# A change to a kernel

A Trainium2 kernel in Tile for eight cores. Each change is traced through the code before it is run; then its result is given, and at the end why.

## The inputs

From the reference program:

~~~python
kernel_name = 'mk_seq_preln_d1_jaxref_r4_11a00e'
~~~

The reference program's inputs, by name, type and shape, before any split over the cores:

~~~text
L0_attn_x: bfloat16 [2, 2048, 1024]
L0_attn_Wq_d: bfloat16 [1024, 12]
L0_attn_bq_d: bfloat16 [12]
L0_attn_W_qk: bfloat16 [12, 128]
L0_attn_b_qk: bfloat16 [128]
L0_attn_Wkv_d: bfloat16 [1024, 4]
L0_attn_bkv_d: bfloat16 [4]
L0_attn_Wv_u: bfloat16 [4, 1024]
L0_attn_bv_u: bfloat16 [1024]
L0_attn_Wo: bfloat16 [1024, 1024]
L0_attn_bo: bfloat16 [1024]
L0_ffn_lora_A: bfloat16 [8, 16, 1024]
L0_ffn_lora_B: bfloat16 [8, 1024, 16]
L0_ffn_W: bfloat16 [1024, 1024]
L0_ffn_bias: bfloat16 [1024]
L0_ffn_lora_weights: bfloat16 [8]
~~~

## The kernel

This version passes the check below.

~~~python
from contextlib import ExitStack
import numpy as np
import ml_dtypes
import concourse.bass as bass
from concourse import mybir
F32 = mybir.dt.float32
BF = mybir.dt.bfloat16
I16 = mybir.dt.int16
I32 = mybir.dt.int32
AF = mybir.ActivationFunctionType
OP = mybir.AluOpType
AX = mybir.AxisListType
ALPHA, GAMMA, FIT = 0.50390625, 0.25, 0.7535041
SAFE_SCORE = 70.0
ALL = [list(range(8))]
CORES = ("core_a", "core_b", "hbm")
bf = ml_dtypes.bfloat16
def input_shard_spec():
    return {
        "L0_attn_x": ("core_a", ("core_b", "hbm"), None),
        "L0_ffn_W": (None, CORES),
        "L0_ffn_lora_A": (None, None, CORES),
    }
def _constants():
    shift = round(-128.0 * np.log2(FIT) * 4) / 4
    c1 = np.zeros((128, 428), np.float32)
    c1[:, 0:128] = np.eye(128)
    selk = c1[0:5, 128:256]
    for j in range(4):
        for l in range(4):
            selk[1 + l, 32 * j + l] = 0.5 if j < 3 else 64.0
        selk[0, 32 * j + 4] = 1.0 if j < 3 else 184.0
    selk[0, 96 + 5] = 16256.0
    selk[0, 96 + 6] = 0.6640625
    selk[0, 96 + 7] = shift
    for l in range(4):
        c1[l, 256 + l] = 2.0
    c1[4, 260:288] = 1.0
    for g in range(1, 4):
        c1[0:13, 300 + 32 * g : 313 + 32 * g] = np.eye(13)
    c1 = c1.astype(bf)
    f = np.zeros((128, 5), np.float32)
    f[:, 0] = 1.0
    f[96:100, 0] = 1.0 / np.log(2.0)
    for h in range(4):
        f[32 * h : 32 * h + 32, 1 + h] = 1.0
    c1[:, 288:298] = f.view(np.uint16).view(bf)
    wqc = np.zeros((128, 8, 4, 32), np.float32)
    for g in range(1, 4):
        wqc[32 * g + 12, :, :, 5] = 1.0
        wqc[32 * g + 12, :, :, 7] = 1.0
    pair = np.tile(np.eye(64, dtype=np.float32) / 1024, (2, 2))
    return c1, wqc.reshape(128, 1024).astype(bf), pair
def kernel(tc, ins, outs):
    nc = tc.nc
    PE, ACT, DVE, POOL = nc.tensor, nc.scalar, nc.vector, nc.gpsimd
    c1_np, wqc_np, pair_np = _constants()
    c_1 = nc.inline_tensor(c1_np, name="c_1")
    c_wq = nc.inline_tensor(wqc_np, name="c_wq")
    c_pair = nc.inline_tensor(pair_np, name="c_pair")
    x_d = ins["L0_attn_x"].rearrange("a s d -> (a s) d")
    out_d = outs[0].rearrange("b s d -> (b s) d").rearrange("(c t p) (h f) -> t h p c f", c=8, t=8, p=64, h=2)
    with ExitStack() as es:
        cp = es.enter_context(tc.tile_pool(name="const", bufs=1))
        wk = es.enter_context(tc.tile_pool(name="work", bufs=2))
        ps = es.enter_context(tc.tile_pool(name="ps", bufs=1, space=bass.MemoryType.PSUM))
        es.enter_context(tc.manual_schedule())
        def bank(tag, dt=F32, n=1, bufs=1):
            w = 512 * n * (1 if dt == F32 else 2)
            return ps.tile([128, w], dt, tag=tag, bufs=bufs, name="ps" + tag)
        def psA(dt=F32):
            return bank("A", dt, 2, 2)
        def psD(dt=F32):
            return bank("D", dt, 1, 2)
        def psV(dt=F32):
            return bank("V", dt)
        def psE(dt=F32):
            return bank("E", dt)
        ACT.preload_act_table_set("natural_log_exp_and_others")
        bsel = nc.tensor.partition_id() // 4
        x_sb = [cp.tile([128, 1024], BF, name=f"x{t}") for t in range(4)]
        c1 = cp.tile([128, 428], BF, name="c1")
        ident = c1[:, 0:128]
        selk = c1[0:5, 128:256]
        selv = c1[0:32, 256:288]
        repl = c1[0:13, 300:428]
        qsc = c1[:, 288:290].bitcast(F32)
        maskb = c1[:, 290:298].bitcast(F32)
        wd = cp.tile([128, 8, 18], BF, name="wd")
        bd = cp.tile([128, 17], BF, name="bd")
        wqk = cp.tile([13, 128], BF, name="wqk")
        wq = cp.tile([128, 8, 4, 32], BF, name="wq")
        POOL.memset(wd[:, :, 12:13], 0.0)
        POOL.memset(wd[:, :, 17:18], 1.0 / 1024)
        POOL.memset(bd[:, 12:13], 1.0)
        nc.sync.dma_start(out=x_sb[0][:], in_=x_d[0:128, :])
        ACT.dma_start(out=c1[:], in_=c_1[:, :])
        ACT.dma_start(out=wd[:, :, 0:12], in_=ins["L0_attn_Wq_d"].rearrange("(p c) n -> p c n", p=128))
        ACT.dma_start(out=wd[:, :, 13:17], in_=ins["L0_attn_Wkv_d"].rearrange("(p c) n -> p c n", p=128))
        nc.sync.dma_start(out=x_sb[1][:], in_=x_d[128:256, :])
        nc.sync.dma_start(out=x_sb[2][:], in_=x_d[256:384, :])
        nc.sync.dma_start(out=x_sb[3][:], in_=x_d[384:512, :])
        nc.sync.dma_start(out=bd[:, 0:12], in_=ins["L0_attn_bq_d"][None, :].broadcast_to([128, 12]))
        nc.sync.dma_start(out=bd[:, 13:17], in_=ins["L0_attn_bkv_d"][None, :].broadcast_to([128, 4]))
        nc.sync.dma_start(out=wqk[0:12, :], in_=ins["L0_attn_W_qk"][:, :])
        nc.sync.dma_start(out=wqk[12:13, :], in_=ins["L0_attn_b_qk"][None, :])
        nc.sync.dma_start(out=wq[:].rearrange("k h j r -> k (h j r)"), in_=c_wq[:, :])
        eps = cp.tile([128, 1], F32, name="eps")
        POOL.memset(eps[:], 1e-5)
        onesd = cp.tile([128, 128], BF, name="onesd")
        POOL.memset(onesd[:], 1.0 / 1024)
        wdc = cp.tile([128, 8, 18], BF, name="wdc")
        POOL.memset(wdc[:, :, 17:18], 1.0 / 1024)
        cb = cp.tile([128, 4, 128], BF, name="cb")
        POOL.memset(cb[:], 0.0)
        ones = cp.tile([128, 128], BF, name="ones")
        POOL.memset(ones[:], 1.0)
        ss = cp.tile([128, 4], F32, name="ss")
        junk = cp.tile([128, 1024], BF, name="junk")
        xT = [wk.tile([128, 8, 128], BF, name="xT", tag="P", bufs=13) for t in range(4)]
        pm = psE()
        cps = psV()
        def down(t):
            for c in range(8):
                PE.matmul(cps[:, t * 32 : t * 32 + 18], xT[t][:, c, :], wdc[:, c, :], start=(c == 0), stop=(c == 7))
        for t in range(4):
            tr = (psD, psD, psA, psA)[t](BF)
            xv = x_sb[t][:].rearrange("p (k c) -> p c k", c=8)
            for c in range(8):
                PE.transpose(tr[:, c * 128 : (c + 1) * 128], xv[:, c, :], ident)
            if t == 0:
                for c in range(8):
                    PE.matmul(pm[:, 0:17], onesd[:], wd[:, c, 0:17], start=(c == 0), stop=(c == 7))
            ACT.activation(junk[:], x_sb[t][:], AF.Square, accum_out=ss[:, t : t + 1])
            DVE.tensor_copy(xT[t][:].rearrange("p c t -> p (c t)"), tr[:, 0:1024])
            if t == 0:
                DVE.tensor_tensor(wdc[:, :, 0:17], wd[:, :, 0:17],
                                  pm[:, None, 0:17].broadcast_to([128, 8, 17]), OP.subtract)
            if t == 2:
                PE.matmul(pm[:, 128:256], repl, wqk[:], start=True, stop=True, skip_group_check=True)
                for a in range(2):
                    DVE.tensor_copy(wq[:, a * 4 : a * 4 + 4, :, 0:4],
                                    pm[:, 128:256].rearrange("k (a j b l) -> k a b j l", a=2, j=4, b=4)[:, a])
            if t >= 1:
                down(t - 1)
        down(3)
        wsq = cp.tile([13, 128], BF, name="wsq")
        POOL.tensor_tensor(wsq[:], wqk[:], wqk[:], OP.mult)
        cv = cps[:, 0:128].rearrange("p (t n) -> p t n", t=4)
        mm = cp.tile([128, 4], F32, name="mm")
        mu = cp.tile([128, 4], F32, name="mu")
        var = cp.tile([128, 4], F32, name="var")
        r1 = cp.tile([128, 4], F32, name="r1")
        cf = cp.tile([128, 4, 17], F32, name="cf")
        DVE.tensor_copy(mu[:], cv[:, :, 17])
        DVE.tensor_tensor(mm[:], mu[:], mu[:], OP.mult)
        DVE.scalar_tensor_tensor(var[:], ss[:], 1.0 / 1024, mm[:], OP.mult, OP.subtract)
        ACT.activation(r1[:], var[:], AF.Ln, bias=eps[:])
        ACT.activation(r1[:], r1[:], AF.Exp, scale=-0.5)
        DVE.tensor_tensor(cf[:], cv[:, :, 0:17], r1[:, :, None].broadcast_to([128, 4, 17]), OP.mult)
        DVE.tensor_tensor(cb[:, :, 0:5], cf[:, :, 12:17], bd[:, None, 12:17].broadcast_to([128, 4, 5]), OP.add)
        DVE.tensor_tensor(cb[:, :, 32:128].rearrange("p t (g n) -> p t g n", g=3)[:, :, :, 0:13],
                          cf[:, :, None, 0:13].broadcast_to([128, 4, 3, 13]),
                          bd[:, None, None, 0:13].broadcast_to([128, 4, 3, 13]), OP.add)
        pq = psD(BF)
        for t in range(4):
            PE.transpose(pq[:, t * 128 : (t + 1) * 128], cb[:, t, :], ident)
        cq = cp.tile([128, 512], BF, name="cq")
        DVE.tensor_copy(cq[:], pq[:, 0:512])
        kall = cp.tile([5, 8, 512], BF, name="kall")
        with tc.collective(replica_groups=ALL, shared_outs=[kall[:]], sems=1) as cc:
            (recv,) = cc.sems
            cc.remote_dma_broadcast_einops(kall[:], cq[0:5, :], remote_sem=recv, repeat="R p f -> S p R f")
            cc.wait_inc(recv, 16, acquire=[kall[:]])
        qf = cp.tile([128, 8, 512], BF, name="qf")
        def q_mm(dsts):
            for hb in range(8):
                for g, (tt, dst) in enumerate(dsts):
                    r = slice(32 + 32 * g, 45 + 32 * g)
                    PE.matmul(dst[:, hb * 64 : (hb + 1) * 64], wq[r, hb, :, :].rearrange("k j r -> k (j r)"),
                              cq[r, tt * 64 : (tt + 1) * 64], start=(hb == 0), stop=(hb == 7), skip_group_check=True)
        qa, qb = psA(), psA()
        qd, qd2, qe, qv_ = psD(), psD(), psE(), psV()
        q_mm([(0, qa[:, 0:512]), (1, qa[:, 512:1024]), (4, qd)])
        ACT.activation(qf[:, 0:2, :].rearrange("p a f -> p (a f)"), qa[:], AF.Copy, scale=qsc)
        DVE.tensor_scalar(qf[:, 4, :], qd[:], qsc, None, OP.mult)
        sqc = cp.tile([128, 4, 45], F32, name="sqc")
        nr = cp.tile([128, 2, 4], F32, name="nr")
        nrm = cp.tile([128, 2], BF, name="nrm")
        DVE.tensor_tensor(sqc[:], cb[:, :, 0:45], cb[:, :, 0:45], OP.mult)
        DVE.tensor_reduce(nr[:, 0, :], sqc[:, :, 32:45], AX.X, OP.add)
        DVE.tensor_reduce(nr[:, 1, :], sqc[:, :, 1:5], AX.X, OP.add)
        DVE.tensor_reduce(nrm[:], nr[:], AX.X, OP.max)
        q_mm([(2, qb[:, 0:512]), (3, qb[:, 512:1024]), (5, qd2)])
        PE.matmul(qe[0:1, 0:128], ones[0:13, 0:1], wsq[:], start=True, stop=True)
        for s in range(2):
            PE.matmul(qe[0:1, 128 + s * 128 : 256 + s * 128], nrm[:, s : s + 1], ident, start=True, stop=True)
        ACT.activation(qf[:, 2:4, :].rearrange("p a f -> p (a f)"), qb[:], AF.Copy, scale=qsc)
        sm = cp.tile([1, 8], F32, name="sm")
        wn = cp.tile([1, 32], F32, name="wn")
        DVE.tensor_reduce(sm[:, 0:2], qe[0:1, 128:384].rearrange("p (s f) -> p s f", s=2), AX.X, OP.max)
        kn = cp.tile([1, 2], BF, name="kn")
        DVE.tensor_copy(kn[:], sm[:, 1:2].broadcast_to([1, 2]))
        knall = cp.tile([1, 8, 2], BF, name="knall")
        with tc.collective(replica_groups=ALL, shared_outs=[knall[:]], sems=1) as cc:
            (recv2,) = cc.sems
            cc.remote_dma_broadcast_einops(knall[:], kn[:], remote_sem=recv2, repeat="R p f -> S p R f")
            cc.wait_inc(recv2, 16, acquire=[knall[:]])
        DVE.tensor_reduce(wn[:], qe[0:1, 0:128].rearrange("p (h l) -> p h l", l=4), AX.X, OP.add)
        DVE.tensor_reduce(sm[:, 2:3], wn[:], AX.X, OP.max)
        DVE.tensor_tensor(sm[:, 3:4], sm[:, 2:3], sm[:, 0:1], OP.mult)
        DVE.tensor_scalar(qf[:, 5, :], qd2[:], qsc, None, OP.mult)
        kf = cp.tile([128, 2048], BF, name="kf")
        ka, kb = psA(), psA()
        for g in range(4):
            dst = (ka, kb)[g // 2][:, (g % 2) * 512 : (g % 2) * 512 + 512]
            PE.matmul(dst, selk, kall[:, bass.ds(bsel * 4 + g, 1), :], start=True, stop=True)
            if g % 2 == 0:
                ACT.copy(kf[:, g * 512 : (g + 1) * 512], dst)
            else:
                DVE.tensor_copy(kf[:, g * 512 : (g + 1) * 512], dst)
        qe2 = psE()
        q_mm([(6, qe2), (7, qv_)])
        DVE.tensor_scalar(qf[:, 6, :], qe2[:], qsc, None, OP.mult)
        ACT.activation(qf[:, 7, :], qv_[:], AF.Copy, scale=qsc)
        flag = cp.tile([1, 1], I32, name="flag")
        DVE.tensor_reduce(sm[:, 4:5], knall[:].rearrange("p r f -> p (r f)"), AX.X, OP.max)
        DVE.tensor_scalar(flag[:], sm[:, 4:5], sm[:, 3:4], 4.0 * SAFE_SCORE * SAFE_SCORE, OP.mult, OP.is_gt)
        need = nc.values_load(flag[:], min_val=0, max_val=1)
        with tc.If(need):
            qall = qf[:].rearrange("p a f -> p (a f)")
            with tc.For_i(0, 64) as i:
                qs = wk.tile([128, 64], BF, name="qs")
                DVE.tensor_copy(qs[:], qall[:, bass.ds(i * 64, 64)])
                mx = wk.tile([64, 4, 4], F32, name="mx")
                for j in range(4):
                    rows = slice(32 * j, 32 * j + 4)
                    for g in range(2):
                        pa = psA()
                        for s in range(2):
                            PE.matmul(pa[0:64, s * 512 : (s + 1) * 512], qs[rows, :],
                                      kf[rows, (2 * g + s) * 512 : (2 * g + s + 1) * 512], start=True, stop=True)
                        DVE.tensor_reduce(mx[:, j, g : g + 1], pa[0:64, :], AX.X, OP.max)
                    DVE.tensor_tensor(mx[:, j, 2:3], mx[:, j, 0:1], mx[:, j, 1:2], OP.max)
                z4 = wk.tile([64, 128], BF, name="z4")
                DVE.memset(z4[:], 0.0)
                DVE.tensor_scalar(z4[:, 4:128:32], mx[:, :, 2], -1.0, None, OP.mult)
                DVE.tensor_scalar(z4[:, 100:101], mx[:, 3, 2:3], -np.log(2.0) / 128, None, OP.mult)
                DVE.tensor_copy(z4[:, 102:103], z4[:, 100:101])
                pd = psD()
                PE.matmul(pd[:, 0:64], z4[:], ident[0:64, 0:64], start=True, stop=True)
                DVE.tensor_tensor(qall[:, bass.ds(i * 64, 64)], qs[:], pd[:, 0:64], OP.add)
        v_act = cp.tile([128, 16, 32], BF, name="v_act")
        v_al = cp.tile([128, 16, 32], BF, name="v_al")
        v_ga = cp.tile([128, 16, 32], BF, name="v_ga")
        def v_feat():
            pv = psE()
            for c in range(16):
                PE.matmul(pv[:, c * 32 : (c + 1) * 32], kf[0:32, c * 128 : (c + 1) * 128], selv,
                          start=(c == 0), stop=(c == 15), skip_group_check=True)
            DVE.tensor_copy(v_act[:].rearrange("p c l -> p (c l)"), pv[:])
            DVE.tensor_scalar(v_al[:], v_act[:], ALPHA, None, OP.mult)
            DVE.tensor_scalar(v_ga[:], v_act[:], GAMMA, None, OP.mult)
        w_sb = cp.tile([128, 8, 128], BF, name="w_sb")
        a_sb = cp.tile([128, 128], BF, name="a_sb")
        coefb = cp.tile([128, 1], BF, name="coefb")
        b_sb = cp.tile([128, 8, 128], BF, name="b_sb")
        wo_sb = cp.tile([128, 8, 1024], BF, name="wo_sb")
        wv_sb = cp.tile([4, 1024], BF, name="wv_sb")
        bv_sb = cp.tile([128, 8], BF, name="bv_sb")
        bo_sb = cp.tile([1, 1024], BF, name="bo_sb")
        fb = cp.tile([128, 512], BF, name="fb")
        x2 = cp.tile([128, 8, 512], BF, name="x2")
        pair = cp.tile([128, 128], F32, name="pair")
        POOL.tensor_copy(w_sb[0:1, 0, 0:1], knall[0:1, 0, 0:1])
        nc.sync.dma_start(out=w_sb[:], in_=ins["L0_ffn_W"].rearrange("(c p) d -> p c d", p=128))
        nc.sync.dma_start(out=a_sb[:], in_=ins["L0_ffn_lora_A"].rearrange("n r d -> (n r) d"))
        nc.sync.dma_start(out=coefb[:], in_=ins["L0_ffn_lora_weights"][:, None].broadcast_to([8, 16]))
        nc.sync.dma_start(out=b_sb[:], in_=ins["L0_ffn_lora_B"].rearrange("n (p c) r -> p n (c r)", p=128))
        nc.sync.dma_start(out=wv_sb[:], in_=ins["L0_attn_Wv_u"][:, :])
        nc.sync.dma_start(out=wo_sb[:], in_=ins["L0_attn_Wo"].rearrange("(c p) d -> p c d", p=128))
        nc.sync.dma_start(out=bv_sb[:], in_=ins["L0_attn_bv_u"].rearrange("(c p) -> p c", p=128))
        nc.sync.dma_start(out=bo_sb[:], in_=ins["L0_attn_bo"][None, :])
        nc.sync.dma_start(out=pair[:], in_=c_pair[:, :])
        nc.sync.dma_start(out=fb[:], in_=ins["L0_ffn_bias"].rearrange("(h f) -> h f", h=2)[:, None, :].broadcast_to([2, 64, 512]))
        x_h = x_d.rearrange("(t p) (h f) -> h p t f", p=64, h=2)
        for h in range(2):
            nc.sync.dma_start(out=x2[h * 64 : h * 64 + 64], in_=x_h[h])
        bt = cp.tile([128, 1024], BF, name="bt")
        a_s = cp.tile([128, 128], BF, name="a_s")
        wsh = cp.tile([128, 1024], BF, name="wsh")
        weff = cp.tile([128, 8, 1024], BF, name="weff")
        wcomb = cp.tile([128, 1024], BF, name="wcomb")
        brow = cp.tile([1, 1024], BF, name="brow")
        hold = {}
        def w_bt():
            coef = cp.tile([128, 1], F32, name="coef")
            POOL.tensor_scalar(coef[:], coefb[:], 2.0, None, OP.mult)
            POOL.tensor_scalar(a_s[:], a_sb[:], coef[:], None, OP.mult)
            p = psE(BF)
            for c in range(8):
                PE.transpose(p[:, c * 128 : (c + 1) * 128], b2[:, c, :, :].rearrange("p n r -> p (n r)"), ident)
            DVE.tensor_copy(bt[:].rearrange("k (p c) -> k c p", c=8), p[:].rearrange("k (c p) -> k c p", c=8))
        def w_eff(h):
            p = psE()
            for q in range(4):
                PE.matmul(p[:, q * 128 : (q + 1) * 128], w_sb[:, h * 4 + q, :], ident, start=(q == 0), stop=False,
                          skip_group_check=True)
            PE.matmul(p[:], a_s[:], bt[:, h * 512 : (h + 1) * 512], start=False, stop=True, skip_group_check=True)
            DVE.tensor_copy(wsh[:, h * 512 : (h + 1) * 512], p[:])
        def w_gather():
            with tc.collective(replica_groups=ALL, shared_outs=[weff[:]], sems=1) as cc:
                (recv,) = cc.sems
                cc.remote_dma_broadcast_einops(weff[:], wsh[:], remote_sem=recv, repeat="R p f -> S p R f")
                cc.wait_inc(recv, 16, acquire=[weff[:]])
        def w_vb():
            p = psE(BF)
            for c in range(8):
                PE.transpose(p[:, c * 4 : c * 4 + 4], wv_sb[:, c * 128 : (c + 1) * 128], ident[0:4, 0:4])
            wvt = cp.tile([128, 8, 4], BF, name="wvt")
            DVE.tensor_copy(wvt[:], p[:, 0:32].rearrange("p (c l) -> p c l", c=8))
            for a in range(2):
                w4 = wvb[:, 528 * a : 528 * a + 640].rearrange("p (j s) -> p j s", s=160)
                for h in range(4):
                    POOL.tensor_scalar(w4[:, :, h * 4 : h * 4 + 4], wvt[:, a * 4 : a * 4 + 4, :], maskb[:, h : h + 1],
                                       None, OP.mult)
        def w_comb(h, q):
            if q == 0:
                hold["p"] = psE()
            p = hold["p"]
            for c in range(q * 2, q * 2 + 2):
                PE.matmul(p[:], wvb[:, c * 128 : (c + 1) * 128], wo_sb[:, c, h * 512 : (h + 1) * 512],
                          start=(c == 0), stop=(c == 7))
            if q == 3:
                DVE.tensor_copy(wcomb[:, h * 512 : (h + 1) * 512], p[:])
        def w_brow(h, q):
            if q == 0:
                hold["p"] = psE()
            p = hold["p"]
            for c in range(q * 2, q * 2 + 2):
                PE.matmul(p[0:1, :], bv_sb[:, c : c + 1], wo_sb[:, c, h * 512 : (h + 1) * 512],
                          start=(c == 0), stop=(c == 7))
            if q == 3:
                DVE.tensor_tensor(brow[:, h * 512 : (h + 1) * 512], p[0:1, :], bo_sb[:, h * 512 : (h + 1) * 512], OP.add)
        b2 = cp.tile([128, 8, 8, 16], BF, name="b2")
        wvb = cp.tile([128, 1168], BF, name="wvb")
        def w_pre():
            POOL.memset(wvb[:], 0.0)
            POOL.tensor_copy(b2[:].rearrange("p c n r -> p n c r"), b_sb[:].rearrange("p n (c r) -> p n c r", c=8))
        bg = [None, v_feat] + [None] * 8 + [w_pre] + [None] * 3 + [w_bt] + [None] * 3 + [lambda: w_eff(0), None, None]
        bg += [lambda: w_eff(1), None, None, w_gather, w_vb, None, None, None]
        for f in (w_comb, w_brow):
            for h in range(2):
                for q in range(4):
                    bg.append(lambda f=f, h=h, q=q: f(h, q))
                bg += [None, None]
        def epilogue(t, ctxT):
            x1 = wk.tile([128, 512], BF, name="x1")
            x1c = wk.tile([128, 512], BF, name="x1c")
            xb = wk.tile([128, 512], BF, name="xb")
            x1T = wk.tile([128, 4, 128], BF, name="x1T")
            st = wk.tile([128, 4], F32, name="st")
            osb = wk.tile([128, 512], BF, name="osb")
            gj = wk.tile([128, 128], F32, name="gj")
            def e3():
                p = psE()
                for h in range(2):
                    PE.matmul(p[h * 64 : h * 64 + 64, :], ctxT[:], wcomb[:, h * 512 : (h + 1) * 512],
                              start=True, stop=False, skip_group_check=True)
                for h in range(2):
                    PE.matmul(p[h * 64 : h * 64 + 64, :], ones[0:1, 0:64], brow[:, h * 512 : (h + 1) * 512],
                              start=False, stop=True, skip_group_check=True)
                DVE.scalar_tensor_tensor(x1[:], p[:], 1.0, x2[:, t, :], OP.mult, OP.add, accum_out=st[:, 0:1])
                POOL.tensor_tensor(xb[:], x1[:], fb[:], OP.add)
            def e4():
                p = psE()
                PE.matmul(p[:, 0:1], pair[:], st[:, 0:1], start=True, stop=True)
                DVE.tensor_scalar(x1c[:], x1[:], p[:, 0:1], None, OP.subtract)
            def e4b():
                p = psE(BF)
                for c in range(4):
                    PE.transpose(p[:, c * 128 : (c + 1) * 128], x1c[:, c * 128 : (c + 1) * 128], ident)
                DVE.tensor_copy(x1T[:].rearrange("p c t -> p (c t)"), p[:, 0:512])
            def e5():
                p = psE()
                for c in range(4):
                    PE.matmul(p[:, 0:128], x1T[:, c, :], x1T[:, c, :], start=(c == 0), stop=(c == 3))
                DVE.tensor_tensor_reduce(gj[:], p[:, 0:128], ident, 1.0, 0.0, OP.mult, OP.add, st[:, 1:2])
            def e6():
                p = psE()
                PE.matmul(p[:, 0:1], pair[:], st[:, 1:2], start=True, stop=True)
                ACT.activation(st[:, 2:3], p[:, 0:1], AF.Ln, bias=eps[:])
                ACT.activation(st[:, 3:4], st[:, 2:3], AF.Exp, scale=-0.5)
            def e7(q):
                if q == 0:
                    hold["f"] = psE()
                p = hold["f"]
                for c in range(q * 2, q * 2 + 2):
                    for h in range(2):
                        PE.matmul(p[h * 64 : h * 64 + 64, :], x1T[:, c % 4, (c // 4) * 64 : (c // 4) * 64 + 64],
                                  weff[:, c, h * 512 : (h + 1) * 512], start=(c == 0), stop=(c == 7),
                                  skip_group_check=True)
                if q == 3:
                    DVE.scalar_tensor_tensor(osb[:], p[:], st[:, 3:4], xb[:], OP.mult, OP.add)
            def e8():
                ev = wk.tile([128, 8, 512], BF, name="ev", bufs=3)
                with tc.collective(replica_groups=ALL, shared_outs=[ev[:]], sems=1) as cc:
                    (recv,) = cc.sems
                    cc.remote_dma_broadcast_einops(ev[:], osb[:], remote_sem=recv, repeat="R p f -> S p R f")
                    cc.wait_inc(recv, 16, acquire=[ev[:]])
                for h in range(2):
                    nc.sync.dma_start(out=out_d[t, h], in_=ev[h * 64 : h * 64 + 64])
            return [None, None, e3, None, e4, None, e4b, None, e5, None, e6] + [
                lambda q=q: e7(q) for q in range(4)] + [None, e8]
        LAG = 9
        T = 8
        Ps, Ds, V = {}, {}, {}
        cur = {}
        def scores(m):
            tt, s = m // 24, m % 24
            A = psA()
            units = [((2 * s + u) // 3, (2 * s + u) % 3) for u in range(2)]
            for u, (kc, j) in enumerate(units):
                PE.matmul(A[:, u * 512 : (u + 1) * 512], kf[32 * j : 32 * j + 32, kc * 128 : (kc + 1) * 128],
                          qf[32 * j : 32 * j + 32, tt, :], start=True, stop=True)
            for kc in range(16):
                if dstep(tt, kc) == s:
                    D = psD()
                    PE.matmul(D[:], kf[96:128, kc * 128 : (kc + 1) * 128], qf[96:128, tt, :], start=True, stop=True)
                    if kc % 2 == 0:
                        cur["u"] = wk.tile([128, 2, 512], I16, name="u", tag="u", bufs=3)
                    DVE.tensor_scalar(cur["u"][:, kc % 2, :], D[:], 0.0, None, OP.max)
                    if kc % 2 == 1:
                        expd(tt, kc // 2)
            P = wk.tile([128, 1024], BF, name="P", tag="P", bufs=13)
            ACT.activation(P[:], A[:], AF.Exp)
            Ps[m] = (P, units)
        def dstep(tt, kc):
            return kc * 3 // 2 if tt < T - 1 else kc * 5 // 4
        def expd(tt, q):
            u = cur["u"][:].rearrange("p k f -> p (k f)")
            z = wk.tile([128, 1024], I16, name="z", tag="z", bufs=3)
            e = wk.tile([128, 1024], I16, name="e", tag="e", bufs=6)
            d = wk.tile([128, 1024], BF, name="d", tag="d", bufs=6)
            DVE.tensor_scalar(z[:], u, 127, 0x3F80, OP.bitwise_and, OP.bitwise_or)
            DVE.tensor_scalar(e[:], u, -128, None, OP.bitwise_and)
            POOL.tensor_tensor(d[:], u.bitcast(BF), z[:].bitcast(BF), OP.mult)
            Ds[tt, q] = (e, d)
        def av(m):
            tt, s = m // 24, m % 24
            if s == 0:
                V[tt] = psV()
            v = V[tt]
            q = s // 3
            e, d = Ds[tt, q]
            work = []
            for h, x, w in ((0, e, v_al), (0, d, v_ga), (1, e, v_al), (1, d, v_ga)):
                work.append((3, w[:, 2 * q + h, :], x[:].bitcast(BF)[:, h * 512 : (h + 1) * 512]))
            dv = ([], work[0:2], work[2:4])[s % 3]
            P, units = Ps.pop(m)
            mm = dv[0:1] + [(j, v_act[:, kc, :], P[:, u * 512 : (u + 1) * 512]) for u, (kc, j) in enumerate(units)]
            for j, w, x in mm + dv[1:]:
                PE.matmul(v[32 * j : 32 * j + 32, :], w, x, start=(tt, j) not in cur, stop=False, skip_group_check=True)
                cur[tt, j] = 1
        def finish(tt):
            ctxT = wk.tile([128, 64], BF, name="ctxT")
            vt = wk.tile([128, 16, 32], F32, name="vt")
            rec = wk.tile([128, 16], F32, name="rec")
            ctx = wk.tile([128, 2, 8, 4], BF, name="ctx")
            DVE.transpose(vt[:].rearrange("p c l -> p (c l)"), V[tt][:])
            DVE.reciprocal(rec[:], vt[:, :, 4])
            DVE.tensor_tensor(ctx[:].rearrange("p t h l -> p h t l"),
                              vt[:].rearrange("p (h t) l -> p h t l", t=2)[:, :, :, 0:4],
                              rec[:].rearrange("p (h t) -> p h t", t=2)[:, :, :, None].broadcast_to([128, 8, 2, 4]),
                              OP.mult)
            DVE.transpose(ctxT[:], ctx[:].rearrange("p t h l -> p (t h l)"))
            return ctxT
        N = 24 * T
        queue = []
        for m in range(N + 40):
            if m < N:
                scores(m)
                queue.append((m, m + LAG + (2 if m % 24 == 0 and m else 0) - max(0, (m - N + 24) // 4)))
            busy = False
            if bg and m >= 1:
                f = bg.pop(0)
                if f:
                    f()
                    busy = True
            done = 0
            while queue and (queue[0][1] <= m or m >= N) and done < (1 if busy else 2):
                k, _ = queue.pop(0)
                av(k)
                done += 1
                if k % 24 == 23:
                    tt = k // 24
                    bg += epilogue(tt, finish(tt))
                    break
            if m >= N and not queue:
                break
        for f in bg:
            if f:
                f()
~~~

## The check

Each version is built for the chip and then run in the instruction-level simulator with its race detector on. The run must end, and the outputs must be finite and agree with the reference within bounds. A version can fail by a data race, a semaphore race, a deadlock, NaN or inf, wrong values, a read of memory that it has not written, or a refusal by the build. The simulator fills memory that was never written with NaN and refuses most reads of bytes that still belong to an earlier tile. Tile gives a tile its slot at its first write; tiles of one tag take their slots in the order in which the code first writes them, while other ready work may be reordered; a deadlock over slots is found when the kernel is built.

## Change 1, to the kernel above

~~~diff
--- before.py
+++ after.py
@@ -50,11 +50,12 @@
         wqc[32 * g + 12, :, :, 5] = 1.0
         wqc[32 * g + 12, :, :, 7] = 1.0
     pair = np.tile(np.eye(64, dtype=np.float32) / 1024, (2, 2))
-    return c1, wqc.reshape(128, 1024).astype(bf), pair
+    return c1[:, 0:128].copy(), c1[:, 128:].copy(), wqc.reshape(128, 1024).astype(bf), pair
 def kernel(tc, ins, outs):
     nc = tc.nc
     PE, ACT, DVE, POOL = nc.tensor, nc.scalar, nc.vector, nc.gpsimd
-    c1_np, wqc_np, pair_np = _constants()
+    c0_np, c1_np, wqc_np, pair_np = _constants()
+    c_0 = nc.inline_tensor(c0_np, name="c_0")
     c_1 = nc.inline_tensor(c1_np, name="c_1")
     c_wq = nc.inline_tensor(wqc_np, name="c_wq")
     c_pair = nc.inline_tensor(pair_np, name="c_pair")
@@ -79,13 +80,14 @@
         ACT.preload_act_table_set("natural_log_exp_and_others")
         bsel = nc.tensor.partition_id() // 4
         x_sb = [cp.tile([128, 1024], BF, name=f"x{t}") for t in range(4)]
-        c1 = cp.tile([128, 428], BF, name="c1")
-        ident = c1[:, 0:128]
-        selk = c1[0:5, 128:256]
-        selv = c1[0:32, 256:288]
-        repl = c1[0:13, 300:428]
-        qsc = c1[:, 288:290].bitcast(F32)
-        maskb = c1[:, 290:298].bitcast(F32)
+        ident_t = cp.tile([128, 128], BF, name="ident")
+        ident = ident_t[:]
+        c1 = cp.tile([128, 300], BF, name="c1")
+        selk = c1[0:5, 0:128]
+        selv = c1[0:32, 128:160]
+        repl = c1[0:13, 172:300]
+        qsc = c1[:, 160:162].bitcast(F32)
+        maskb = c1[:, 162:170].bitcast(F32)
         wd = cp.tile([128, 8, 18], BF, name="wd")
         bd = cp.tile([128, 17], BF, name="bd")
         wqk = cp.tile([13, 128], BF, name="wqk")
@@ -93,13 +95,14 @@
         POOL.memset(wd[:, :, 12:13], 0.0)
         POOL.memset(wd[:, :, 17:18], 1.0 / 1024)
         POOL.memset(bd[:, 12:13], 1.0)
-        nc.sync.dma_start(out=x_sb[0][:], in_=x_d[0:128, :])
-        ACT.dma_start(out=c1[:], in_=c_1[:, :])
-        ACT.dma_start(out=wd[:, :, 0:12], in_=ins["L0_attn_Wq_d"].rearrange("(p c) n -> p c n", p=128))
+        nc.sync.dma_start(out=ident_t[:], in_=c_0[:, :])
+        ACT.dma_start(out=x_sb[0][:], in_=x_d[0:128, :])
+        nc.sync.dma_start(out=wd[:, :, 0:12], in_=ins["L0_attn_Wq_d"].rearrange("(p c) n -> p c n", p=128))
         ACT.dma_start(out=wd[:, :, 13:17], in_=ins["L0_attn_Wkv_d"].rearrange("(p c) n -> p c n", p=128))
         nc.sync.dma_start(out=x_sb[1][:], in_=x_d[128:256, :])
         nc.sync.dma_start(out=x_sb[2][:], in_=x_d[256:384, :])
         nc.sync.dma_start(out=x_sb[3][:], in_=x_d[384:512, :])
+        nc.sync.dma_start(out=c1[:], in_=c_1[:, :])
         nc.sync.dma_start(out=bd[:, 0:12], in_=ins["L0_attn_bq_d"][None, :].broadcast_to([128, 12]))
         nc.sync.dma_start(out=bd[:, 13:17], in_=ins["L0_attn_bkv_d"][None, :].broadcast_to([128, 4]))
         nc.sync.dma_start(out=wqk[0:12, :], in_=ins["L0_attn_W_qk"][:, :])
@@ -136,16 +139,17 @@
             if t == 0:
                 DVE.tensor_tensor(wdc[:, :, 0:17], wd[:, :, 0:17],
                                   pm[:, None, 0:17].broadcast_to([128, 8, 17]), OP.subtract)
-            if t == 2:
-                PE.matmul(pm[:, 128:256], repl, wqk[:], start=True, stop=True, skip_group_check=True)
-                for a in range(2):
-                    DVE.tensor_copy(wq[:, a * 4 : a * 4 + 4, :, 0:4],
-                                    pm[:, 128:256].rearrange("k (a j b l) -> k a b j l", a=2, j=4, b=4)[:, a])
-            if t >= 1:
-                down(t - 1)
+            if t >= 2:
+                down(t - 2)
+        down(2)
         down(3)
+        pw = psE()
+        PE.matmul(pw[:, 0:128], repl, wqk[:], start=True, stop=True)
         wsq = cp.tile([13, 128], BF, name="wsq")
         POOL.tensor_tensor(wsq[:], wqk[:], wqk[:], OP.mult)
+        for a in range(2):
+            ACT.copy(wq[:, a * 4 : a * 4 + 4, :, 0:4],
+                     pw[:, 0:128].rearrange("k (a j b l) -> k a b j l", a=2, j=4, b=4)[:, a])
         cv = cps[:, 0:128].rearrange("p (t n) -> p t n", t=4)
         mm = cp.tile([128, 4], F32, name="mm")
         mu = cp.tile([128, 4], F32, name="mu")
@@ -182,8 +186,9 @@
         qa, qb = psA(), psA()
         qd, qd2, qe, qv_ = psD(), psD(), psE(), psV()
         q_mm([(0, qa[:, 0:512]), (1, qa[:, 512:1024]), (4, qd)])
+        q_mm([(2, qb[:, 0:512]), (3, qb[:, 512:1024]), (5, qd2)])
         ACT.activation(qf[:, 0:2, :].rearrange("p a f -> p (a f)"), qa[:], AF.Copy, scale=qsc)
-        DVE.tensor_scalar(qf[:, 4, :], qd[:], qsc, None, OP.mult)
+        ACT.activation(qf[:, 2:4, :].rearrange("p a f -> p (a f)"), qb[:], AF.Copy, scale=qsc)
         sqc = cp.tile([128, 4, 45], F32, name="sqc")
         nr = cp.tile([128, 2, 4], F32, name="nr")
         nrm = cp.tile([128, 2], BF, name="nrm")
@@ -191,13 +196,12 @@
         DVE.tensor_reduce(nr[:, 0, :], sqc[:, :, 32:45], AX.X, OP.add)
         DVE.tensor_reduce(nr[:, 1, :], sqc[:, :, 1:5], AX.X, OP.add)
         DVE.tensor_reduce(nrm[:], nr[:], AX.X, OP.max)
-        q_mm([(2, qb[:, 0:512]), (3, qb[:, 512:1024]), (5, qd2)])
         PE.matmul(qe[0:1, 0:128], ones[0:13, 0:1], wsq[:], start=True, stop=True)
         for s in range(2):
             PE.matmul(qe[0:1, 128 + s * 128 : 256 + s * 128], nrm[:, s : s + 1], ident, start=True, stop=True)
-        ACT.activation(qf[:, 2:4, :].rearrange("p a f -> p (a f)"), qb[:], AF.Copy, scale=qsc)
         sm = cp.tile([1, 8], F32, name="sm")
         wn = cp.tile([1, 32], F32, name="wn")
+        DVE.tensor_scalar(qf[:, 4, :], qd[:], qsc, None, OP.mult)
         DVE.tensor_reduce(sm[:, 0:2], qe[0:1, 128:384].rearrange("p (s f) -> p s f", s=2), AX.X, OP.max)
         kn = cp.tile([1, 2], BF, name="kn")
         DVE.tensor_copy(kn[:], sm[:, 1:2].broadcast_to([1, 2]))
@@ -206,26 +210,26 @@
             (recv2,) = cc.sems
             cc.remote_dma_broadcast_einops(knall[:], kn[:], remote_sem=recv2, repeat="R p f -> S p R f")
             cc.wait_inc(recv2, 16, acquire=[knall[:]])
+        kf = cp.tile([128, 2048], BF, name="kf")
+        ka, kb = psA(), psA()
+        for g in range(4):
+            PE.matmul((ka, kb)[g // 2][:, (g % 2) * 512 : (g % 2) * 512 + 512], selk,
+                      kall[:, bass.ds(bsel * 4 + g, 1), :], start=True, stop=True)
+        qe2 = psD()
+        q_mm([(6, qe2), (7, qv_)])
+        ACT.copy(kf[:, 0:512], ka[:, 0:512])
+        DVE.tensor_copy(kf[:, 512:1024], ka[:, 512:1024])
+        ACT.copy(kf[:, 1024:1536], kb[:, 0:512])
+        DVE.tensor_copy(kf[:, 1536:2048], kb[:, 512:1024])
         DVE.tensor_reduce(wn[:], qe[0:1, 0:128].rearrange("p (h l) -> p h l", l=4), AX.X, OP.add)
         DVE.tensor_reduce(sm[:, 2:3], wn[:], AX.X, OP.max)
         DVE.tensor_tensor(sm[:, 3:4], sm[:, 2:3], sm[:, 0:1], OP.mult)
-        DVE.tensor_scalar(qf[:, 5, :], qd2[:], qsc, None, OP.mult)
-        kf = cp.tile([128, 2048], BF, name="kf")
-        ka, kb = psA(), psA()
-        for g in range(4):
-            dst = (ka, kb)[g // 2][:, (g % 2) * 512 : (g % 2) * 512 + 512]
-            PE.matmul(dst, selk, kall[:, bass.ds(bsel * 4 + g, 1), :], start=True, stop=True)
-            if g % 2 == 0:
-                ACT.copy(kf[:, g * 512 : (g + 1) * 512], dst)
-            else:
-                DVE.tensor_copy(kf[:, g * 512 : (g + 1) * 512], dst)
-        qe2 = psE()
-        q_mm([(6, qe2), (7, qv_)])
-        DVE.tensor_scalar(qf[:, 6, :], qe2[:], qsc, None, OP.mult)
-        ACT.activation(qf[:, 7, :], qv_[:], AF.Copy, scale=qsc)
         flag = cp.tile([1, 1], I32, name="flag")
         DVE.tensor_reduce(sm[:, 4:5], knall[:].rearrange("p r f -> p (r f)"), AX.X, OP.max)
         DVE.tensor_scalar(flag[:], sm[:, 4:5], sm[:, 3:4], 4.0 * SAFE_SCORE * SAFE_SCORE, OP.mult, OP.is_gt)
+        ACT.activation(qf[:, 7, :], qv_[:], AF.Copy, scale=qsc)
+        ACT.activation(qf[:, 6, :], qe2[:], AF.Copy, scale=qsc)
+        DVE.tensor_scalar(qf[:, 5, :], qd2[:], qsc, None, OP.mult)
         need = nc.values_load(flag[:], min_val=0, max_val=1)
         with tc.If(need):
             qall = qf[:].rearrange("p a f -> p (a f)")
@@ -291,8 +295,11 @@
         wsh = cp.tile([128, 1024], BF, name="wsh")
         weff = cp.tile([128, 8, 1024], BF, name="weff")
         wcomb = cp.tile([128, 1024], BF, name="wcomb")
-        brow = cp.tile([1, 1024], BF, name="brow")
-        hold = {}
+        browp = cp.tile([128, 2, 512], BF, name="browp")
+        bb = cp.tile([128, 512], BF, name="bb")
+        bvp = cp.tile([128, 8, 32], BF, name="bvp")
+        sel4 = cp.tile([128, 64], BF, name="sel4")
+        keep = {}
         def w_bt():
             coef = cp.tile([128, 1], F32, name="coef")
             POOL.tensor_scalar(coef[:], coefb[:], 2.0, None, OP.mult)
@@ -326,34 +333,47 @@
                                        None, OP.mult)
         def w_comb(h, q):
             if q == 0:
-                hold["p"] = psE()
-            p = hold["p"]
+                keep["p"] = psE()
+            p = keep["p"]
             for c in range(q * 2, q * 2 + 2):
                 PE.matmul(p[:], wvb[:, c * 128 : (c + 1) * 128], wo_sb[:, c, h * 512 : (h + 1) * 512],
                           start=(c == 0), stop=(c == 7))
             if q == 3:
                 DVE.tensor_copy(wcomb[:, h * 512 : (h + 1) * 512], p[:])
-        def w_brow(h, q):
-            if q == 0:
-                hold["p"] = psE()
-            p = hold["p"]
-            for c in range(q * 2, q * 2 + 2):
-                PE.matmul(p[0:1, :], bv_sb[:, c : c + 1], wo_sb[:, c, h * 512 : (h + 1) * 512],
-                          start=(c == 0), stop=(c == 7))
-            if q == 3:
-                DVE.tensor_tensor(brow[:, h * 512 : (h + 1) * 512], p[0:1, :], bo_sb[:, h * 512 : (h + 1) * 512], OP.add)
+        def w_brow(h):
+            sl = slice(h * 512, (h + 1) * 512)
+            p = psE()
+            for k in range(2):
+                for g in range(4):
+                    c = 4 * k + g
+                    PE.matmul(p[32 * g : 32 * g + 32, :], bvp[:, c, :], wo_sb[:, c, sl], start=(k == 0),
+                              stop=(k == 1 and g > 0), skip_group_check=True)
+            PE.matmul(p[0:32, :], ident[0:1, 0:32], bo_sb[:, sl], start=False, stop=True, skip_group_check=True)
+            DVE.tensor_copy(browp[:, h, :], p[:])
+        def w_bb():
+            p = psE()
+            for h in range(2):
+                PE.matmul(p[h * 64 : h * 64 + 64, :], sel4[:], browp[:, h, :], start=True, stop=True,
+                          skip_group_check=True)
+            DVE.tensor_copy(bb[:], p[:])
+        def w_x2(t):
+            POOL.tensor_tensor(x2[:, t, :], x2[:, t, :], bb[:], OP.add)
         b2 = cp.tile([128, 8, 8, 16], BF, name="b2")
         wvb = cp.tile([128, 1168], BF, name="wvb")
         def w_pre():
             POOL.memset(wvb[:], 0.0)
+            POOL.memset(bvp[:], 0.0)
+            POOL.tensor_copy(bvp[:, :, 0], bv_sb[:])
+            POOL.memset(sel4[:], 0.0)
+            for g in range(4):
+                POOL.memset(sel4[32 * g : 32 * g + 1, :], 1.0)
             POOL.tensor_copy(b2[:].rearrange("p c n r -> p n c r"), b_sb[:].rearrange("p n (c r) -> p n c r", c=8))
-        bg = [None, v_feat] + [None] * 8 + [w_pre] + [None] * 3 + [w_bt] + [None] * 3 + [lambda: w_eff(0), None, None]
-        bg += [lambda: w_eff(1), None, None, w_gather, w_vb, None, None, None]
-        for f in (w_comb, w_brow):
-            for h in range(2):
-                for q in range(4):
-                    bg.append(lambda f=f, h=h, q=q: f(h, q))
-                bg += [None, None]
+        Z = (0, None)
+        bg = [Z, (400, v_feat)] + [Z] * 6 + [(0, w_pre)] + [Z] * 3 + [(600, w_bt), Z, Z]
+        bg += [(650, lambda: w_eff(0)), Z, (650, lambda: w_eff(1)), Z, (0, w_gather), (300, w_vb), Z, Z]
+        for h in range(2):
+            bg += [(635, lambda h=h, q=q: w_comb(h, q)) for q in range(4)] + [Z]
+        bg += [(900, lambda: w_brow(0)), Z, (900, lambda: w_brow(1)), Z, (372, w_bb), Z, (0, lambda: w_x2(0))]
         def epilogue(t, ctxT):
             x1 = wk.tile([128, 512], BF, name="x1")
             x1c = wk.tile([128, 512], BF, name="x1c")
@@ -361,31 +381,26 @@
             x1T = wk.tile([128, 4, 128], BF, name="x1T")
             st = wk.tile([128, 4], F32, name="st")
             osb = wk.tile([128, 512], BF, name="osb")
-            gj = wk.tile([128, 128], F32, name="gj")
+            gj = wk.tile([128, 512], BF, name="gj")
             def e3():
                 p = psE()
                 for h in range(2):
                     PE.matmul(p[h * 64 : h * 64 + 64, :], ctxT[:], wcomb[:, h * 512 : (h + 1) * 512],
                               start=True, stop=False, skip_group_check=True)
-                for h in range(2):
-                    PE.matmul(p[h * 64 : h * 64 + 64, :], ones[0:1, 0:64], brow[:, h * 512 : (h + 1) * 512],
-                              start=False, stop=True, skip_group_check=True)
                 DVE.scalar_tensor_tensor(x1[:], p[:], 1.0, x2[:, t, :], OP.mult, OP.add, accum_out=st[:, 0:1])
                 POOL.tensor_tensor(xb[:], x1[:], fb[:], OP.add)
             def e4():
                 p = psE()
                 PE.matmul(p[:, 0:1], pair[:], st[:, 0:1], start=True, stop=True)
                 DVE.tensor_scalar(x1c[:], x1[:], p[:, 0:1], None, OP.subtract)
+                DVE.tensor_tensor_reduce(gj[:], x1c[:], x1c[:], 1.0, 0.0, OP.mult, OP.add, st[:, 1:2])
+                if t < 7:
+                    w_x2(t + 1)
             def e4b():
                 p = psE(BF)
                 for c in range(4):
                     PE.transpose(p[:, c * 128 : (c + 1) * 128], x1c[:, c * 128 : (c + 1) * 128], ident)
                 DVE.tensor_copy(x1T[:].rearrange("p c t -> p (c t)"), p[:, 0:512])
-            def e5():
-                p = psE()
-                for c in range(4):
-                    PE.matmul(p[:, 0:128], x1T[:, c, :], x1T[:, c, :], start=(c == 0), stop=(c == 3))
-                DVE.tensor_tensor_reduce(gj[:], p[:, 0:128], ident, 1.0, 0.0, OP.mult, OP.add, st[:, 1:2])
             def e6():
                 p = psE()
                 PE.matmul(p[:, 0:1], pair[:], st[:, 1:2], start=True, stop=True)
@@ -393,8 +408,8 @@
                 ACT.activation(st[:, 3:4], st[:, 2:3], AF.Exp, scale=-0.5)
             def e7(q):
                 if q == 0:
-                    hold["f"] = psE()
-                p = hold["f"]
+                    keep["f"] = psE()
+                p = keep["f"]
                 for c in range(q * 2, q * 2 + 2):
                     for h in range(2):
                         PE.matmul(p[h * 64 : h * 64 + 64, :], x1T[:, c % 4, (c // 4) * 64 : (c // 4) * 64 + 64],
@@ -410,9 +425,8 @@
                     cc.wait_inc(recv, 16, acquire=[ev[:]])
                 for h in range(2):
                     nc.sync.dma_start(out=out_d[t, h], in_=ev[h * 64 : h * 64 + 64])
-            return [None, None, e3, None, e4, None, e4b, None, e5, None, e6] + [
-                lambda q=q: e7(q) for q in range(4)] + [None, e8]
-        LAG = 9
+            return [Z, Z, (372, e3), Z, (200, e4), Z, (400, e4b), (200, e6), Z] + [
+                (635, lambda q=q: e7(q)) for q in range(4)] + [Z, (0, e8)]
         T = 8
         Ps, Ds, V = {}, {}, {}
         cur = {}
@@ -434,7 +448,8 @@
                         expd(tt, kc // 2)
             P = wk.tile([128, 1024], BF, name="P", tag="P", bufs=13)
             ACT.activation(P[:], A[:], AF.Exp)
-            Ps[m] = (P, units)
+            for u, (kc, j) in enumerate(units):
+                Ps[tt, kc, j] = P[:, u * 512 : (u + 1) * 512]
         def dstep(tt, kc):
             return kc * 3 // 2 if tt < T - 1 else kc * 5 // 4
         def expd(tt, q):
@@ -446,22 +461,17 @@
             DVE.tensor_scalar(e[:], u, -128, None, OP.bitwise_and)
             POOL.tensor_tensor(d[:], u.bitcast(BF), z[:].bitcast(BF), OP.mult)
             Ds[tt, q] = (e, d)
-        def av(m):
-            tt, s = m // 24, m % 24
-            if s == 0:
+        def av(tt, kc):
+            if kc == 0:
                 V[tt] = psV()
             v = V[tt]
-            q = s // 3
-            e, d = Ds[tt, q]
-            work = []
-            for h, x, w in ((0, e, v_al), (0, d, v_ga), (1, e, v_al), (1, d, v_ga)):
-                work.append((3, w[:, 2 * q + h, :], x[:].bitcast(BF)[:, h * 512 : (h + 1) * 512]))
-            dv = ([], work[0:2], work[2:4])[s % 3]
-            P, units = Ps.pop(m)
-            mm = dv[0:1] + [(j, v_act[:, kc, :], P[:, u * 512 : (u + 1) * 512]) for u, (kc, j) in enumerate(units)]
-            for j, w, x in mm + dv[1:]:
-                PE.matmul(v[32 * j : 32 * j + 32, :], w, x, start=(tt, j) not in cur, stop=False, skip_group_check=True)
-                cur[tt, j] = 1
+            e, d = Ds[tt, kc // 2]
+            half = slice((kc % 2) * 512, (kc % 2) * 512 + 512)
+            mm = [(3, v_al, e[:].bitcast(BF)[:, half])] + [(j, v_act, Ps[tt, kc, j]) for j in range(3)]
+            mm += [(3, v_ga, d[:, half])]
+            for i, (j, w, x) in enumerate(mm):
+                PE.matmul(v[32 * j : 32 * j + 32, :], w[:, kc, :], x, start=(kc == 0 and i < 4), stop=(kc == 15 and i > 0),
+                          skip_group_check=True)
         def finish(tt):
             ctxT = wk.tile([128, 64], BF, name="ctxT")
             vt = wk.tile([128, 16, 32], F32, name="vt")
@@ -477,27 +487,31 @@
             return ctxT
         N = 24 * T
         queue = []
-        for m in range(N + 40):
+        for tt in range(T):
+            for kc in range(16):
+                p = (3 * kc + 2) // 2 + 2
+                d = dstep(tt, kc | 1) + 6 + (kc % 2)
+                hold = 2 if tt and kc < 2 else 0
+                queue.append((tt, kc, 24 * tt + max(p, d) + hold))
+        credit = 0
+        m = 0
+        while m < N or queue or bg:
             if m < N:
                 scores(m)
-                queue.append((m, m + LAG + (2 if m % 24 == 0 and m else 0) - max(0, (m - N + 24) // 4)))
-            busy = False
-            if bg and m >= 1:
-                f = bg.pop(0)
+            credit = min(credit + 532, 850)
+            while queue and (queue[0][2] <= m or m >= N):
+                tt, kc, _ = queue.pop(0)
+                av(tt, kc)
+                credit -= 635
+                if kc == 15:
+                    bg += epilogue(tt, finish(tt))
+                if m < N:
+                    break
+            while bg and (bg[0][0] <= credit + 330 or m >= N):
+                cost, f = bg.pop(0)
+                credit -= cost
                 if f:
                     f()
-                    busy = True
-            done = 0
-            while queue and (queue[0][1] <= m or m >= N) and done < (1 if busy else 2):
-                k, _ = queue.pop(0)
-                av(k)
-                done += 1
-                if k % 24 == 23:
-                    tt = k // 24
-                    bg += epilogue(tt, finish(tt))
+                elif m < N:
                     break
-            if m >= N and not queue:
-                break
-        for f in bg:
-            if f:
-                f()
+            m += 1
~~~

### Trace

1. Hunks in order.
 - Constants: `c1` splits into `ident` [128,128] and `c1` [128,300], with new column offsets.
 - Loads are spread differently over the two issuing queues.
 - Prologue: `down` lags by two; `wq` is filled from a new `pw = psE()` by ACT.
 - Query phase: `q_mm` groups move earlier; `qe2` changes from tag E to tag D; the evacuations move.
 - Background: `browp`, `bb`, `bvp`, `sel4` and `w_x2` replace `brow`; `hold` becomes `keep`; entries become (cost, f) pairs.
 - Epilogue: `e5` becomes a `tensor_tensor_reduce` in `e4`; `e3` loses its bias matmuls.
 - `av` is now per (tt, kc); the main loop is paced by `credit`.

2. Constant offsets. Subtracting 128 from the old ones: selk 0:128, selv 128:160, repl 172:300, qsc 160:162, maskb 162:170. All match. The bitcasts start at bytes 320 and 324, both multiples of 4.

3. `wq` and `pw`. Tag E has one slot. `pm` is last read by the `wdc` subtraction at t=0, so `pw` can follow. `ACT.copy(wq[..., 0:4], ...)` precedes the first `q_mm`, and `qe` takes E after it. ScalarE may read PSUM and write bf16 to SBUF. `down(0)` runs at t=2, `down(1)` at t=3, then 2 and 3; each column group finishes before the next start, so clearing the bank's bits harms no open sum.

4. Tag D (two slots): tr0, tr1, pq, qd, qd2, qe2. `qe2` needs the slot of `qd`, whose reader `DVE.tensor_scalar(qf[:, 4, :], qd[:], ...)` stands earlier and needs only finished matmuls. Tag A: `ka` and `kb` follow `qa` and `qb`, both read earlier by ACT. Tag V: `qv_` follows `cps`. No cycle here. All of `qf` is written before `values_load`.

5. Bias rows. Is `browp` complete? `bvp` is zeroed with column 0 filled, so each 32-row group g yields its partial sum in row 32g and zeros elsewhere; `ident[0:1, 0:32]` adds `bo` to row 0. Each group starts in its own quadrant, and the Trainium skill's PSUM page bounds the clearing to bank and quadrants written. `sel4` then sums rows 0, 32, 64 and 96. `w_x2(0)` is ahead of the first `e3` in the FIFO, and `w_x2(t + 1)` is in `e4` of t, ahead of `e3` of t+1. The values hold up to bf16 rounding.

6. `e3` ends with `stop=False`. The same PSUM page says the last flag has no observable effect on hardware, so there the DVE read sees the data. `gj` is bf16, but the sum goes to `st`, which is F32; over 512 columns it equals the old Gram diagonal.

7. `av`. Starts occur at kc=0 for i=0..3, one per quadrant j=3,0,1,2; i=4 accumulates on j=3. Dues for tt=0: 7, 8, 10, 11, ..., 28, 29. For tt=1: kc 0 to 5 issue at m=33..38, then 40, 41, ..., 52, 53. A P tile waits about 9 steps, under the 13 slots. `e` and `d` (six slots, a new pair every three steps) also fit.

8. Pacing. `finish(tt)` is called at the av of kc=15: m=29, 53, 77. It is not gated by credit, while its reader `e3` sits in `bg`, which is. `ctxT = wk.tile([128, 64], BF, name="ctxT")` has the pool's `bufs=2`. Is `e3` of t=0 issued before `finish(2)` writes the third `ctxT`?
 Per 24 steps credit gains 24*532 = 12768 and 16 avs take 10160, leaving 2608. One epilogue costs 372+200+400+200+2540 = 3712. The initial list costs 9852.

9. Credit by hand. m=1: capped at 850, `v_feat` leaves 450. m=2..6: one Z each, capped at 850, so unused credit is lost. m=7: 850-635=215, `w_pre` runs. m=12: 644, `w_bt` leaves 44. m=15: 370, `w_eff(0)` leaves -280. m=21: 372, `w_eff(1)` leaves -278. m=24: 48, gather and `w_vb` leave -252. m=27: the last Z before `w_comb`.
 m=29: `finish(0)`, credit -132. `w_comb(0, q)` runs at m=30, 32, 42 and 48. m=53: `finish(1)`, credit -64. `w_comb(1, q)` runs at m=54, 55, 66 and 72, the last leaving -116. m=75: 210, and `w_brow(0)` needs 900 <= 540: refused. m=77: credit 4 after the av, and `finish(2)` runs. Both `w_brow`, `w_bb`, `w_x2(0)` and all of epilogue 0 are still in `bg`.

10. Consequence. The third `ctxT` is first written by `DVE.transpose(ctxT[:], ...)` in `finish(2)`. Its slot belongs to `ctxT` of t=0, whose only reader is the `e3` matmul, issued later. Could PE get there anyway? `w_brow(0)` is issued at m=79 (850 <= cap, 900 <= 1180). Its E bank is freed only by `DVE.tensor_copy(browp...)`, after `finish(2)` on DVE. `w_brow(1)`, `w_bb` and `e3` all queue for that single E slot. The D tiles of later `scores` also need DVE clamps that come after `finish(2)`. So DVE waits for PE's `e3` and PE waits for DVE.

11. Would reordering break the cycle? Only if DVE work from later in the code moved ahead of the blocked transpose. The kernel enters `tc.manual_schedule()`, which reads as keeping the written order. ScalarE and VectorE queues are strict FIFO once issued, so the engine itself cannot overtake.

12. Remaining: `keep["p"]` and `keep["f"]` are used only by consecutive FIFO entries, and the integer `hold` no longer collides with a dict. At m>=N all entries drain, too late for this.

13. Weighing: arithmetic, layouts and flags hold. The slot cycle on `ctxT` is fixed by build-time constants and arises at m=77 under written order. The forecast is a deadlock over slots; the residual doubt is scheduler reordering.

Verdict before the run: it deadlocks (chance of passing: 10 in 100).

### Result

The version deadlocked.

~~~text
concourse.bass_interp.DeadlockException: Deadlock detected!
Tile ctxT_1596 (needed by I-1603, InstStreamTranspose from kernel.py::486) is waiting for a slot of tag 'ctxT' (without tag= or offset=, a tile's tag is its name) of pool 'work' (bufs=2); all of that tag's slots are held by ctxT_1266, ctxT_936.
Tile psD_1653 (needed by I-1654, InstMatmult from kernel.py::443) is waiting for a slot of tag 'D' of pool 'ps' (bufs=2); all of that tag's slots are held by psD_1614, psD_1623.
If the tiles on a line above must be live at the same time, raise bufs= for their tag or give some of them another tag.
Core 0, ins I-1617, InstTensorScalarPtr from kernel.py::446 deadlocked waiting for instruction I-1603, InstStreamTranspose from kernel.py::486 to start in instruction I-1617
Core 0, ins I-1625, InstTensorScalarPtr from kernel.py::446 deadlocked waiting for instruction I-1617, InstTensorScalarPtr from kernel.py::446 to start in instruction I-1625
Core 0, ins I-1629, InstTensorScalarPtr from kernel.py::460 deadlocked waiting for instruction I-1625, InstTensorScalarPtr from kernel.py::446 to complete in instruction I-1629
Core 0, ins I-1629, InstTensorScalarPtr from kernel.py::460 deadlocked waiting for instruction I-1617, InstTensorScalarPtr from kernel.py::446 to complete in instruction I-1629
Core 0, ins I-1630, InstTensorScalarPtr from kernel.py::461 deadlocked waiting for instruction I-1625, InstTensorScalarPtr from kernel.py::446 to complete in instruction I-1630
Core 0, ins I-1630, InstTensorScalarPtr from kernel.py::461 deadlocked waiting for instruction I-1617, InstTensorScalarPtr from kernel.py::446 to complete in instruction I-1630
Core 0, ins I-1630, InstTensorScalarPtr from kernel.py::461 deadlocked waiting for instruction I-1629, InstTensorScalarPtr from kernel.py::460 to start in instruction I-1630
[cut]
~~~

## Trying a fix

Step 10 found it: I-1603, the transpose of `finish(2)`, wants a `ctxT` slot; ctxT_936 and ctxT_1266 await `e3`. As `bg` grows by 3712 - 2608 per query tile, every `finish` needs its own slot: `bufs=T`. `vt` on one slot repays the space.

~~~diff
--- before.py
+++ after.py
@@ -474,6 +474,6 @@
                           skip_group_check=True)
         def finish(tt):
-            ctxT = wk.tile([128, 64], BF, name="ctxT")
-            vt = wk.tile([128, 16, 32], F32, name="vt")
+            ctxT = wk.tile([128, 64], BF, name="ctxT", bufs=T)
+            vt = wk.tile([128, 16, 32], F32, name="vt", bufs=1)
             rec = wk.tile([128, 16], F32, name="rec")
             ctx = wk.tile([128, 2, 8, 4], BF, name="ctx")
~~~

Eight `finish` calls now take eight slots, so none waits for a later `e3`. The other epilogue tiles begin inside the FIFO and keep their order. Six more `ctxT` slots cost 768 bytes per partition; one `vt` slot fewer gives back 2048, and all its readers stand on DVE before the next `finish`. SBUF stays tight, about 212 thousand bytes by hand against about 212,800. A race in the new `sel4` fills or bf16 rounding of `bb` could still show. Chance of passing: 85 in 100.

The patched version passed the check.

The run confirms that `bufs=T` ends the deadlock and that one `vt` slot passes; the patched version was not run on a chip. It cures the fault and gives up no part of the change. "every `finish` needs its own slot" is false: credit lets `e3` of t=0 out well before `finish(7)`, so eight is a safe bound. Whether SBUF needed the smaller `vt` stays untested. The pacing of `bg` is another place to mend.

## Why change 1 failed

The rule is that tiles of one tag share its `bufs` slots, and a slot frees only after the last use of its tile, read or write. A first write that needs the slot never starts if that reader itself waits for the write, be it through the order of an engine or through other slots.

In the kernel before change 1 one `bg` entry left per step, whatever its cost, so `e3` of t=0, index 55, came at m=56, ahead of `finish(2)`. Nothing else held that order.

On a chip. The build stops while the instructions are being ordered, so no program exists and nothing reaches a chip.

The trace in hindsight. The forecast was right, and by the real cause. Steps 8 to 10 decided it: the ungated `finish(tt)`, the gated `e3`, two `ctxT` slots, and the credit count to m=77. These steps hold, and the patched version, which gives `ctxT` more slots and leaves the pacing alone, bears them out.

Step 10 also named the D tiles, which is the link the message prints; its E-slot chain is not in the printed part. Step 11 rested on a guess about `tc.manual_schedule()`; the result shows that the later clamps did not pass the blocked transpose. The trace named no second fault, and the last run showed none.

To carry over. When a static emission loop is re-paced by a budget, and tiles are written outside the budget but read inside it, run the budget by hand until the writer has used `bufs` slots, and check that the oldest tile's reader has been emitted before the next write, or can run while that write is blocked.
